# A change to a kernel

A Trainium2 kernel in Tile for eight cores. Each change is traced through the code before it is run; then its result is given, and at the end why.

## The inputs

From the reference program:

~~~python
kernel_name = 'mk_adaln_ffn_d2_seqx_r4_6e4a70'
~~~

The reference program's inputs, by name, type and shape, before any split over the cores:

~~~text
x: bfloat16 [64, 64, 256]
cond_512: bfloat16 [64, 128]
L0_cond_weight: bfloat16 [256, 256]
L0_cond_bias: bfloat16 [256]
L0_cond_affine_w: bfloat16 [256, 128]
L0_cond_affine_b: bfloat16 [256]
L0_ffn_w1: bfloat16 [1024, 256]
L0_ffn_conv_w: bfloat16 [1024, 1, 3]
L0_ffn_conv_b: bfloat16 [1024]
L0_ffn_w2: bfloat16 [256, 1024]
L1_cond_W_dec: bfloat16 [128, 7710]
L1_cond_b_dec: bfloat16 [7710]
L1_cond_V: bfloat16 [30, 256]
L1_ffn_W_fc: bfloat16 [1024, 256]
L1_ffn_ln_w: bfloat16 [1024]
L1_ffn_ln_b: bfloat16 [1024]
L1_ffn_W_proj: bfloat16 [256, 1024]
~~~

## The kernel

This version passes the check below. Lines that stand in the diff are not repeated here, as marked.

~~~python
# ... lines 1 to 3 stand in the diff
from concourse import mybir
from concourse.kernels.custom_comms.operand import get_peer_info
from concourse.libnrt import ArmIdentity, PhysicalAddress
A = mybir.AluOpType
AF = mybir.ActivationFunctionType
DT = mybir.dt
BF, F32, F16, I16 = DT.bfloat16, DT.float32, DT.float16, DT.int16
PSUM = bass.MemoryType.PSUM
POOL, SP = mybir.EngineType.Pool, mybir.EngineType.SP
# ... lines 13 to 19 stand in the diff
        arm = ArmIdentity(k, n=NARMS)
        table[(arm.node_id_4, arm.logical)] = arm.pa
    return table
def kernel(tc: tile.TileContext, ins: dict, outs: list) -> None:
    nc = tc.nc
    out = outs[0]
    v, s, g, pe = nc.vector, nc.scalar, nc.gpsimd, nc.tensor
    ranks = _ranks()
    PE_, ACT, DVE = mybir.EngineType.PE, mybir.EngineType.Activation, mybir.EngineType.DVE
    with (
        tc.tile_pool(name="const", bufs=1) as cp,
        tc.tile_pool(name="work", bufs=2) as wp,
        tc.tile_pool(name="pf", bufs=2, space=PSUM) as pf,
        tc.tile_pool(name="pc", bufs=2, space=PSUM) as pc,
# ... lines 34 to 39 stand in the diff
        def bank(pool, shape, dt=F32):
            per = 512 if dt == F32 else 1024
            n = int(np.prod(shape[1:]))
            assert n <= per
            t = pool.tile([128, per], dt, name=pool.name)[0:shape[0], 0:n]
            if len(shape) == 3:
                t = t.rearrange("p (a b) -> p a b", b=shape[2])
            elif len(shape) == 4:
                t = t.rearrange("p (a b c) -> p a b c", b=shape[2], c=shape[3])
            return t
        aff = T([128, 2, 128], BF, "aff")
# ... lines 51 to 143 stand in the diff
        wsq = T([128, 2, 256], BF, "wsq")
        st = T([128, 2, 8], F32, "st")
        st2 = T([128, 2, 8], BF, "st2")
# ... lines 147 to 173 stand in the diff
                pe.matmul(p[:, oc, :], lhsT=wsq[:, cc, oc * 128:(oc + 1) * 128], rhs=st2[:, cc, :], start=cc == 0, stop=cc == 1)
        dsq = T([128, 2, 8], F32, "dsq")
# ... lines 176 to 228 stand in the diff
            am = wp.tile([128, 2], F32, name="am")
            v.tensor_reduce(am[:], y[:], mybir.AxisListType.X, A.max, apply_absolute_value=True)
            v.tensor_scalar(am[:], am[:], 1.0 / 127, 256.0 / 127, A.mult, A.min)
            v.tensor_scalar(am[:], am[:], 1e-5 / 127, None, A.max)
# ... lines 233 to 255 stand in the diff
        def ffn1(n):
            h, jj = n // 4, n % 4
# ... lines 258 to 264 stand in the diff
                v.tensor_copy(dst, src)
            else:
                s.copy(dst, src)
        def conv(n):
            h, jj = n // 4, n % 4
            p = bank(pc, [128, 2, 256])
            for i in range(2):
                j = 2 * jj + i
                for k in range(3):
                    pe.matmul(p[:, i, :].rearrange("p (b q) -> p b q", q=64), lhsT=diag[:, j, k, :], rhs=hpad[:, j, 4 * h:4 * h + 4, k:k + 64], start=k == 0, stop=k == 2)
            for i in range(2):
                j = 2 * jj + i
                s.activation(hs[h][:, j, :], p[:, i, :], AF.Silu, bias=cbf[:, j:j + 1])
        def htr(n):
            h, jj = n // 4, n % 4
            if jj == 0:
                hT[h] = [bank(ph, [128, 1024], BF) for _ in range(2)]
            for t in range(2):
                for i in range(2):
                    j = 2 * jj + i
                    pe.transpose(hT[h][t][:, j * 128:(j + 1) * 128], hs[h][:, j, t * 128:(t + 1) * 128], ident[:])
        def hmax(n):
            h, jj = n // 4, n % 4
            if jj % 2:
                for t in range(2):
                    v.tensor_reduce(amh[h][:, t, jj // 2:jj // 2 + 1], hT[h][t][:, (jj - 1) * 256:(jj + 1) * 256], mybir.AxisListType.X, A.max, apply_absolute_value=True)
        hq, am2 = {}, {}
        def hquant(h):
            am = wp.tile([128, 2], F32, name="amx")
            v.tensor_tensor(am[:], amh[h][:, :, 0], amh[h][:, :, 1], A.max)
            v.tensor_scalar(am[:], am[:], 1.0 / 127, 1e-5 / 127, A.mult, A.max)
            sc = wp.tile([128, 2], F32, name="sch")
            v.reciprocal(sc[:], am[:])
            am2[h] = am
            for t in range(2):
# ... lines 300 to 350 stand in the diff
            for k in range(30):
                pe.matmul(p[:, k, :], lhsT=wv[:, cc, k, :], rhs=condT[:], start=True, stop=True)
            v.tensor_tensor(U[:, cc, :, 0:30].rearrange("p b k -> p k b"), p, bdec[:, cc, :].unsqueeze(2).to_broadcast([128, 30, 8]), A.add)
        def umat2():
            p = bank(pm, [30, 8])
            pe.matmul(p, lhsT=wdec[:, 7680:7710], rhs=condT[:], start=True, stop=True)
# ... lines 357 to 366 stand in the diff
        x1T = T([128, 2, 4, 128], BF, "x1T")
        zT = T([128, 4, 128], BF, "zT")
        qTs, s2s = {}, {}
        def hqT(t):
            pt = bank(pm, [128, 8, 128], F16)
            for j in range(8):
                pe.transpose(pt[:, j, :], hq[t][:, j * 128:(j + 1) * 128], identh[:])
            qT = wp.tile([128, 8, 128], BF, name="qT")
            v.tensor_scalar(qT[:], pt, -1536.0, 127.0, A.add, A.min)
            qTs[t] = qT
# ... lines 377 to 386 stand in the diff
            pt = bank(pm, [128, 2, 128], BF)
            for cc in range(2):
                pe.transpose(pt[:, cc, :], x1[:, t, cc * 128:(cc + 1) * 128], ident[:])
            v.tensor_copy(x1T[:, :, t, :], pt)
        def zmat(t):
            p = bank(pm, [128, 2, 64])
            for i in range(2):
                for cc in range(2):
                    pe.matmul(p[:, i, :], lhsT=U[:, cc, 2 * t + i, :], rhs=x1T[:, cc, t, i * 64:(i + 1) * 64], start=cc == 0, stop=cc == 1)
            v.tensor_tensor(zT[:, t, :].rearrange("k (b s) -> k b s", s=64), p, u256[:, 2 * t:2 * t + 2].unsqueeze(2).to_broadcast([128, 2, 64]), A.add)
        gt = T([128, 4, 8, 128], BF, "gt")
        g2 = T([128, 4, 8, 128], BF, "g2")
        o = T([128, 4, 256], BF, "o")
        pP, rs, nm = {}, {}, {}
        def fc(t):
            for a in range(2):
# ... lines 403 to 418 stand in the diff
            v.scalar_tensor_tensor(msq[:], nmu[:], nmu[:], lneps[:], A.mult, A.subtract)
            var = wp.tile([128, 1], F32, name="var")
            v.scalar_tensor_tensor(var[:], q, 2.0 ** -10, msq[:], A.mult, A.subtract)
            rstd = wp.tile([128, 1], F32, name="rstd")
            g.tensor_tensor(rstd[:], var[:], mhalf[:], A.pow)
# ... lines 424 to 539 stand in the diff
~~~

## The check

Each version is built for the chip and then run in the instruction-level simulator with its race detector on. The run must end, and the outputs must be finite and agree with the reference within bounds. A version can fail by a data race, a semaphore race, a deadlock, NaN or inf, wrong values, a read of memory that it has not written, or a refusal by the build. The simulator fills memory that was never written with NaN and refuses most reads of bytes that still belong to an earlier tile. Tile gives a tile its slot at its first write; tiles of one tag take their slots in the order in which the code first writes them, while other ready work may be reordered; a deadlock over slots is found when the kernel is built.

## Change 1, to the kernel above

~~~diff
--- before.py
+++ after.py
@@ -1,3 +1,4 @@
+import contextlib
 import numpy as np
 import concourse.bass as bass
 import concourse.tile as tile
@@ -13,7 +14,16 @@
 NARMS = 256
 def input_shard_spec():
     b = ("core_a", "core_b", "hbm")
-    return {"x": (b, None, None), "cond_512": (b, None)}
+    return {
+        "x": (b, None, None),
+        "cond_512": (b, None),
+        "L0_ffn_w1": (b, None),
+        "L0_ffn_w2": (None, b),
+        "L1_ffn_W_fc": (b, None),
+        "L1_ffn_W_proj": (None, b),
+        "L1_ffn_ln_w": (b,),
+        "L1_ffn_ln_b": (b,),
+    }
 def _ranks():
     table = {}
     for k in range(NARMS):
@@ -34,6 +44,7 @@
         tc.tile_pool(name="ph", bufs=2, space=PSUM) as ph,
         tc.tile_pool(name="pm", bufs=2, space=PSUM) as pm,
         tc.manual_schedule(engines={PE_, ACT, DVE, POOL, SP}),
+        contextlib.ExitStack() as es,
     ):
         def T(shape, dt, name):
             return cp.tile(shape, dt, name=name)
@@ -51,93 +62,124 @@
         cond = T([8, 128], BF, "cond")
         wt = T([128, 2, 256], BF, "wt")
         x = T([128, 4, 256], BF, "x")
-        w1 = T([128, 8, 256], BF, "w1")
-        w2 = T([128, 2, 1024], BF, "w2")
-        wfc = T([128, 8, 256], BF, "wfc")
-        wpj = T([128, 2, 1024], BF, "wpj")
+        wsh = [T([128, 256], BF, f"wsh{i}") for i in range(4)]
         wdec = T([128, 7710], BF, "wdec")
         V = T([30, 256], BF, "V")
-        cw = T([128, 24], BF, "cw")
+        cw = T([128, 8, 3], BF, "cw")
         cb = T([128, 8], BF, "cb")
-        lnw = T([128, 8], BF, "lnw")
-        lnb = T([128, 8], BF, "lnb")
+        lnw = T([128, 1], BF, "lnw")
+        lnb = T([128, 1], BF, "lnb")
         affb = T([128, 2], BF, "affb")
         biasB = T([128, 256], BF, "biasB")
         bdec = T([128, 2, 30], BF, "bdec")
         bdec2 = T([30, 1], BF, "bdec2")
-        w1src = ins["L0_ffn_w1"][:, :].rearrange("(p j) c -> p j c", p=128)
-        xsrc = ins["x"][:, :, :].rearrange("b s c -> (b s) c").rearrange("(t p) c -> p t c", p=128)
+        landm = [T([1, 8, n], F32, f"landm{n}") for n in (1, 3)]
+        land1 = T([128, 8, 256], BF, "land1")
+        land2 = T([128, 8, 256], BF, "land2")
+        land3 = T([128, 8, 642], BF, "land3")
+        land = [T([128, 8, 256], BF, f"dst{t}") for t in range(4)]
+        junk = T([128, 512], BF, "junk")
+        epsd = T([128, 1], F32, "epsd")
+        cc_ = es.enter_context(tc.collective(
+            replica_groups=[list(range(8))],
+            shared_outs=[l[:] for l in [*landm, land1, land2, land3, *land]], sems=9))
+        nc.sync.dma_start(wsh[0][:], ins["L0_ffn_w1"][:, :])
+        s.dma_start(aff[:], ins["L0_cond_affine_w"][:, :].rearrange("(j p) w -> p j w", p=128))
         nc.sync.dma_start(cond[:], ins["cond_512"][:, :])
-        nc.sync.dma_start(aff[:], ins["L0_cond_affine_w"][:, :].rearrange("(j p) w -> p j w", p=128))
         s.dma_start(wt[:], ins["L0_cond_weight"][:, :].rearrange("(j p) c -> p j c", p=128))
-        nc.sync.dma_start(w1[:, 0:4, :], w1src[:, 0:4, :])
-        s.dma_start(w1[:, 4:8, :], w1src[:, 4:8, :])
-        nc.sync.dma_start(x[:], xsrc)
-        nc.sync.dma_start(w2[:], ins["L0_ffn_w2"][:, :].rearrange("(d p) h -> p d h", p=128))
-        nc.sync.dma_start(wfc[:], ins["L1_ffn_W_fc"][:, :].rearrange("(p j) c -> p j c", p=128))
-        nc.sync.dma_start(wpj[:], ins["L1_ffn_W_proj"][:, :].rearrange("(d p) h -> p d h", p=128))
-        nc.sync.dma_start(wdec[:], ins["L1_cond_W_dec"][:, :])
+        nc.sync.dma_start(x[:], ins["x"][:, :, :].rearrange("b s c -> (b s) c").rearrange("(t p) c -> p t c", p=128))
+        nc.sync.dma_start(wsh[1][:].rearrange("p (d h) -> p d h", d=2), ins["L0_ffn_w2"][:, :].rearrange("(d p) h -> p d h", p=128))
+        nc.sync.dma_start(wsh[2][:], ins["L1_ffn_W_fc"][:, :])
+        nc.sync.dma_start(wsh[3][:].rearrange("p (d h) -> p d h", d=2), ins["L1_ffn_W_proj"][:, :].rearrange("(d p) h -> p d h", p=128))
+        nc.sync.dma_start(wdec[:, 0:3840], ins["L1_cond_W_dec"][:, 0:3840])
+        nc.sync.dma_start(wdec[:, 3840:7710], ins["L1_cond_W_dec"][:, 3840:7710])
         nc.sync.dma_start(V[:], ins["L1_cond_V"][:, :])
         nc.sync.dma_start(bdec[:], ins["L1_cond_b_dec"][0:7680].rearrange("(c p k) -> p c k", p=128, k=30))
         nc.sync.dma_start(bdec2[:], ins["L1_cond_b_dec"][7680:7710].rearrange("(p o) -> p o", o=1))
-        nc.sync.dma_start(lnw[:], ins["L1_ffn_ln_w"][:].rearrange("(p j) -> p j", p=128))
-        nc.sync.dma_start(lnb[:], ins["L1_ffn_ln_b"][:].rearrange("(p j) -> p j", p=128))
+        nc.sync.dma_start(lnw[:], ins["L1_ffn_ln_w"][:].rearrange("(p o) -> p o", o=1))
+        nc.sync.dma_start(lnb[:], ins["L1_ffn_ln_b"][:].rearrange("(p o) -> p o", o=1))
         ident = T([128, 128], BF, "ident")
         identh = T([128, 128], F16, "identh")
         onesf = T([128, 128], F32, "onesf")
-        onesb = T([128, 1], BF, "onesb")
+        onesb = T([128, 128], BF, "onesb")
         mhalf = T([128, 1], F32, "mhalf")
         lneps = T([128, 1], F32, "lneps")
-        epsd = T([128, 1], F32, "epsd")
-        junk = T([128, 2048], BF, "junk")
-        hot = T([8, 512], BF, "hot")
+        hot = T([8, 8, 64], BF, "hot")
         Vp = T([128, 2, 128], BF, "Vp")
         U = T([128, 2, 8, 128], BF, "U")
         u256 = T([128, 8], F32, "u256")
         hpad = T([128, 8, 8, 66], BF, "hpad")
         diag = T([128, 8, 3, 128], BF, "diag")
-        W = T([128, 8, 257], BF, "W")
+        pay = T([128, 642], BF, "pay")
+        v.memset(junk[:], 0.0)
         v.memset(epsd[:], 1e-8)
         g.memset(ident[:], 0.0)
         g.affine_select(out=ident[:], in_=ident[:], compare_op=A.not_equal, fill=1.0, base=0, pattern=[[-1, 128]], channel_multiplier=1)
-        s.activation(junk[:, 0:1], epsd[:], AF.Sqrt)
+        s.activation(junk[0:1, 0:1], epsd[0:1, :], AF.Sqrt)
         g.dma_start(affb[:], ins["L0_cond_affine_b"][:].rearrange("(j p) -> p j", p=128))
-        g.dma_start(cw[:], ins["L0_ffn_conv_w"][:, :, :].rearrange("(p j) o k -> p (j o k)", p=128))
+        g.dma_start(cw[:], ins["L0_ffn_conv_w"][:, :, :].rearrange("(j p) o k -> p j (o k)", p=128))
         g.dma_start(biasB[:], ins["L0_cond_bias"][:].rearrange("(o c) -> o c", o=1).to_broadcast([128, 256]))
-        g.dma_start(cb[:], ins["L0_ffn_conv_b"][:].rearrange("(p j) -> p j", p=128))
-        v.memset(onesf[:], 2.0 ** -18)
+        g.dma_start(cb[:], ins["L0_ffn_conv_b"][:].rearrange("(j p) -> p j", p=128))
+        v.memset(onesf[:], 1.0)
         v.memset(onesb[:], 1.0)
         v.memset(mhalf[:], -0.5)
         v.memset(lneps[:], 1e-5)
         v.memset(hpad[:].rearrange("p j b s -> p (j b) s")[:, :, 0:66:65], 0.0)
         v.memset(Vp[:], 0.0)
-        v.memset(U[:], 0.0)
         v.memset(u256[:], 0.0)
-        v.memset(W[:, :, 256:257], 1.0)
-        g.memset(hot[:], 1.0)
-        g.affine_select(out=hot[:], in_=hot[:], compare_op=A.is_ge, fill=0.0, base=0, pattern=[[1, 512]], channel_multiplier=-64)
-        g.affine_select(out=hot[:], in_=hot[:], compare_op=A.is_ge, fill=0.0, base=63, pattern=[[-1, 512]], channel_multiplier=64)
-        g.affine_select(
-            out=diag[:].rearrange("p j k q -> p (j k) q"), in_=cw[:].unsqueeze(2).to_broadcast([128, 24, 128]),
-            compare_op=A.is_equal, fill=0.0, base=0, pattern=[[0, 24], [-1, 128]], channel_multiplier=1)
-        absacc = T([128, 16], F32, "absacc")
-        def abspart(w, i):
-            s.activation(junk[:, 0:int(np.prod(w.shape[1:]))], w, AF.Abs, accum_out=absacc[:, i:i + 1])
-        def mean(i0, n, name, op, eps):
-            ps = bank(pm, [128, 1])
-            for i in range(n):
-                pe.matmul(ps, lhsT=onesf[:], rhs=absacc[:, i0 + i:i0 + i + 1], start=i == 0, stop=i == n - 1)
-            m = T([128, 1], F32, name + "m")
-            r = T([128, 1], F32, name + "r")
-            v.tensor_scalar(m[:], ps, eps, None, op)
-            v.reciprocal(r[:], m[:])
-            return m, r
-        def quant(eng, dst, w, r, tmp):
-            eng.tensor_scalar(tmp, w, r, None if eng is v else 0.0, A.mult, *(() if eng is v else (A.add,)))
-            if eng is v:
-                eng.tensor_scalar(dst, tmp, -1.0, 1.0, A.max, A.min)
-            else:
-                eng.tensor_scalar(dst, tmp, 1.0, -1.0, A.min, A.max)
+        v.memset(pay[:, 384:385], 1.0)
+        v.memset(pay[:, 641:642], 0.0)
+        def warm(pool, n):
+            p = bank(pool, [128, 512])
+            for _ in range(n):
+                pe.matmul(p, lhsT=junkw[:], rhs=junk[:], start=True, stop=True)
+        junkw = T([128, 128], BF, "junkw")
+        v.memset(junkw[:], 0.0)
+        warm(pc, 4)
+        def diag_part(j0, j1):
+            n = (j1 - j0) * 3
+            g.affine_select(
+                out=diag[:, j0:j1].rearrange("p j k q -> p (j k) q"), in_=cw[:, j0:j1].rearrange("p j k -> p (j k)").unsqueeze(2).to_broadcast([128, n, 128]),
+                compare_op=A.is_equal, fill=0.0, base=0, pattern=[[0, n], [-1, 128]], channel_multiplier=1)
+        absacc = T([128, 4], F32, "absacc")
+        msend = T([128, 4], F32, "msend")
+        ms = T([128, 4], F32, "ms")
+        mr = T([128, 4], F32, "mr")
+        junk2 = T([128, 256], BF, "junk2")
+        def shard_abs(i):
+            s.activation(junk2[:], wsh[i][:], AF.Abs, accum_out=absacc[:, i:i + 1])
+        def send_mean(k):
+            i0, n = ((0, 1), (1, 3))[k]
+            p = bank(pm, [128, n])
+            pe.matmul(p, lhsT=onesf[:], rhs=absacc[:, i0:i0 + n], start=True, stop=True)
+            s.mul(msend[:, i0:i0 + n], p, 2.0 ** -18)
+            cc_.remote_dma_broadcast_einops(landm[k][:], msend[0:1, i0:i0 + n], remote_sem=cc_.sems[k], repeat="R p f -> S p R f")
+            cc_.wait_inc(cc_.sems[k], 16, acquire=[landm[k][:]])
+        def recv_mean(k):
+            i0, n = ((0, 1), (1, 3))[k]
+            p = bank(pm, [128, 8 * n])
+            pe.matmul(p, lhsT=onesf[0:1, :], rhs=landm[k][:].rearrange("p r n -> p (r n)"), start=True, stop=True)
+            v.tensor_reduce(ms[:, i0:i0 + n], p.rearrange("p (r n) -> p n r", n=n), mybir.AxisListType.X, A.add)
+            v.tensor_scalar(ms[:, k:k + 1], ms[:, k:k + 1], 1e-5, None, A.max)
+            if k:
+                v.tensor_scalar(ms[:, 2:4], ms[:, 2:4], 1e-6, None, A.add)
+            v.reciprocal(mr[:, i0:i0 + n], ms[:, i0:i0 + n])
+        qi4 = T([128, 4, 256], I16, "qi4")
+        q4 = T([128, 4, 256], BF, "q4")
+        def shard_quant(i):
+            v.tensor_scalar(qi4[:, i, :], wsh[i][:], mr[:, i:i + 1], None, A.mult)
+            v.tensor_scalar(q4[:, i, :], qi4[:, i, :], -1.0, 1.0, A.max, A.min)
+        def shard_tr(i):
+            p = bank(pm, [128, 2, 128], BF)
+            for d in range(2):
+                pe.transpose(p[:, d, :], q4[:, i, d * 128:(d + 1) * 128], ident[:])
+            return p.rearrange("p d q -> p (d q)")
+        w1s = T([128, 256], BF, "w1s")
+        w2s = T([128, 256], BF, "w2s")
+        fs = T([128, 2, 128], BF, "fs")
+        def share(k, dst, src):
+            cc_.remote_dma_broadcast_einops(dst[:], src[:], remote_sem=cc_.sems[k], repeat="R p f -> S p R f")
+            cc_.wait_inc(cc_.sems[k], 16, acquire=[dst[:]])
         affT = T([128, 2, 128], BF, "affT")
         condT = T([128, 8], BF, "condT")
         wT = T([128, 2, 256], BF, "wT")
@@ -147,27 +189,33 @@
         affbf = T([128, 2], F32, "affbf")
         cbf = T([128, 8], F32, "cbf")
         gain = float(1.0 / np.sqrt(128).astype(np.float32))
+        shard_abs(0)
         p = bank(pm, [128, 8], BF)
         pe.transpose(p, cond[:], ident[0:8, 0:8])
         v.tensor_copy(condT[:], p)
+        v.tensor_copy(hot[:], ident[0:8, 0:8].unsqueeze(2).to_broadcast([8, 8, 64]))
+        v.tensor_copy(identh[:], ident[:])
+        send_mean(0)
+        diag_part(0, 2)
         p = bank(pm, [128, 2, 128], BF)
         for j in range(2):
             pe.transpose(p[:, j, :], aff[:, j, :], ident[:])
         v.tensor_copy(affT[:], p)
-        v.tensor_copy(identh[:], ident[:])
         p2 = bank(pf, [128, 2, 256], BF)
         for cc in range(2):
             for oc in range(2):
                 pe.transpose(p2[:, cc, oc * 128:(oc + 1) * 128], wt[:, oc, cc * 128:(cc + 1) * 128], ident[:])
-        v.tensor_copy(wT[:], p2)
+        s.copy(wT[:], p2)
+        v.tensor_copy(affbf[:], affb[:])
         p = bank(pm, [128, 2, 8])
         for j in range(2):
             pe.matmul(p[:, j, :], lhsT=affT[:, j, :], rhs=condT[:], start=True, stop=True)
-        v.tensor_copy(affbf[:], affb[:])
         for j in range(2):
             v.tensor_scalar(st[:, j, :], p[:, j, :], gain, affbf[:, j:j + 1], A.mult, A.add)
         v.tensor_tensor(st2[:], st[:], st[:], A.mult)
         v.tensor_tensor(wsq[:], wT[:], wT[:], A.mult)
+        recv_mean(0)
+        shard_quant(0)
         p = bank(pm, [128, 2, 8])
         for oc in range(2):
             for cc in range(2):
@@ -176,53 +224,50 @@
         dcoT = T([128, 2, 8], BF, "dcoT")
         dco = T([8, 2, 128], BF, "dco")
         s.activation(dsq[:], p, AF.Sqrt, bias=epsd[:])
-        abspart(w1[:, 0:4, :], 0)
-        abspart(w1[:, 4:8, :], 1)
-        s.activation(junk[:, 0:1], epsd[:], AF.Silu)
+        xmT = T([128, 2, 8, 64], BF, "xmT")
+        def xm_half(h):
+            p = bank(pf, [128, 2, 2, 128], BF)
+            for cc in range(2):
+                for i in range(2):
+                    pe.transpose(p[:, cc, i, :], x[:, 2 * h + i, cc * 128:(cc + 1) * 128], ident[:])
+            for cc in range(2):
+                v.tensor_tensor(xmT[:, cc, 4 * h:4 * h + 4, :], p[:, cc].rearrange("p t (b s) -> p (t b) s", s=64), st[:, cc, 4 * h:4 * h + 4].unsqueeze(2).to_broadcast([128, 4, 64]), A.mult)
+        py, D = [], []
+        def xw_half(h):
+            p = bank(ph, [128, 2, 256])
+            py.append(p)
+            for i in range(2):
+                t = 2 * h + i
+                for cc in range(2):
+                    pe.matmul(p[:, i, :], lhsT=xmT[:, cc, 2 * t:2 * t + 2, :].rearrange("p b s -> p (b s)"), rhs=wT[:, cc, :], start=cc == 0, stop=cc == 1)
+        def d_half(h):
+            p = bank(pc, [128, 2, 256])
+            D.append(p)
+            for i in range(2):
+                t = 2 * h + i
+                pe.matmul(p[:, i, :], lhsT=hot[:].rearrange("b c s -> b (c s)")[:, t * 128:(t + 1) * 128], rhs=dco[:].rearrange("b o c -> b (o c)"), start=True, stop=True)
+        xm_half(0)
         with nc.allow_low_precision(reason="bf16 matmul operand"):
             v.reciprocal(dcoT[:], dsq[:])
         p = bank(pm, [8, 2, 128], BF)
         for oc in range(2):
             pe.transpose(p[:, oc, :], dcoT[:, oc, :], ident[:])
         v.tensor_copy(dco[:], p)
-        xmT = T([128, 2, 8, 64], BF, "xmT")
-        for cc in range(2):
-            p = bank(pf, [128, 4, 128], BF)
-            for t in range(4):
-                pe.transpose(p[:, t, :], x[:, t, cc * 128:(cc + 1) * 128], ident[:])
-            v.tensor_tensor(xmT[:, cc], p.rearrange("p t (b s) -> p (t b) s", s=64), st[:, cc, :].unsqueeze(2).to_broadcast([128, 8, 64]), A.mult)
-        q1i = T([128, 8, 256], I16, "q1i")
-        q1 = T([128, 8, 256], BF, "q1")
-        w1T = T([128, 2, 8, 128], BF, "w1T")
-        m1, r1 = mean(0, 2, "w1", A.max, 1e-5)
-        D = [bank(pc, [128, 2, 256]) for _ in range(2)]
-        for t in range(4):
-            pe.matmul(D[t // 2][:, t % 2, :], lhsT=hot[:, t * 128:(t + 1) * 128], rhs=dco[:].rearrange("b o c -> b (o c)"), start=True, stop=True)
-        Ds = T([128, 4, 256], F32, "Ds")
-        for h in range(2):
-            s.copy(Ds[:, 2 * h:2 * h + 2, :], D[h])
-        py = []
-        for h in range(2):
-            p = bank(ph, [128, 2, 256])
-            py.append(p)
-            for i in range(2):
-                t = 2 * h + i
-                for cc in range(2):
-                    pe.matmul(p[:, i, :], lhsT=xmT[:, cc, 2 * t:2 * t + 2, :].rearrange("p b s -> p (b s)"), rhs=wT[:, cc, :], start=cc == 0, stop=cc == 1)
-        def w1_half(a):
-            quant(v, q1[:, 4 * a:4 * a + 4, :], w1[:, 4 * a:4 * a + 4, :], r1[:], q1i[:, 4 * a:4 * a + 4, :])
-            p = bank(pf, [128, 2, 4, 128], BF)
-            for j in range(4):
-                for cc in range(2):
-                    pe.transpose(p[:, cc, j, :], q1[:, 4 * a + j, cc * 128:(cc + 1) * 128], ident[:])
-            s.copy(w1T[:, :, 4 * a:4 * a + 4, :], p)
+        s.copy(w1s[:], shard_tr(0))
+        share(2, land1, w1s)
+        xw_half(0)
+        d_half(0)
         xq = T([128, 4, 256], BF, "xq")
         xqT = T([128, 2, 4, 128], BF, "xqT")
         ys = {}
+        Ds = T([128, 4, 256], F32, "Ds")
         def y_half(h):
             y = wp.tile([128, 2, 256], F32, name="y")
-            v.tensor_tensor(y[:], py[h], Ds[:, 2 * h:2 * h + 2, :], A.mult)
-            (v if h == 0 else g).tensor_tensor(y[:], y[:], biasB[:].unsqueeze(1).to_broadcast([128, 2, 256]), A.add)
+            s.copy(Ds[:, 2 * h:2 * h + 2, :], D[h])
+            for i in range(2):
+                v.tensor_tensor(y[:, i, :], py[h][:, i, :], Ds[:, 2 * h + i, :], A.mult)
+            for i in range(2):
+                (v if h == 0 else g).tensor_tensor(y[:, i, :], y[:, i, :], biasB[:], A.add)
             ys[h] = y
         def xq_half(h):
             y = ys[h]
@@ -233,23 +278,31 @@
             sc = wp.tile([128, 2], F32, name="sc")
             v.reciprocal(sc[:], am[:])
             sd = wp.tile([128, 2], F32, name="sd")
-            v.tensor_scalar(sd[:], am[:], m1[:], None, A.mult)
+            v.tensor_scalar(sd[:], am[:], ms[:, 0:1], None, A.mult)
             pt = bank(pm, [128, 2, 2, 128], BF)
+            qi = wp.tile([128, 2, 256], I16, name="qi")
+            for i in range(2):
+                v.tensor_scalar(qi[:, i, :], y[:, i, :], sc[:, i:i + 1], 127.0, A.mult, A.min)
             for i in range(2):
                 t = 2 * h + i
-                qi = wp.tile([128, 256], I16, name="qi")
-                v.tensor_scalar(qi[:], y[:, i, :], sc[:, i:i + 1], 127.0, A.mult, A.min)
-                v.tensor_scalar(xq[:, t, :], qi[:], -127.0, sd[:, i:i + 1], A.max, A.mult)
+                v.tensor_scalar(xq[:, t, :], qi[:, i, :], -127.0, sd[:, i:i + 1], A.max, A.mult)
                 for cc in range(2):
                     pe.transpose(pt[:, cc, i, :], xq[:, t, cc * 128:(cc + 1) * 128], ident[:])
             s.copy(xqT[:, :, 2 * h:2 * h + 2, :], pt)
-        w1_half(0)
+        for i in (1, 2, 3):
+            shard_abs(i)
         y_half(0)
+        send_mean(1)
+        diag_part(2, 5)
+        xm_half(1)
+        xw_half(1)
+        d_half(1)
         xq_half(0)
-        w1_half(1)
+        recv_mean(1)
         y_half(1)
+        diag_part(5, 8)
         v.tensor_copy(cbf[:], cb[:])
-        abspart(w2[:], 2)
+        s.activation(junk[0:1, 0:1], epsd[0:1, :], AF.Silu)
         Fp, Cp, hT = {}, {}, {}
         hs = [T([128, 8, 256], BF, f"hs{h}") for h in range(2)]
         amh = [T([128, 2, 4], F32, f"amh{h}") for h in range(2)]
@@ -258,7 +311,7 @@
             p = bank(pf, [128, 2, 256])
             for i in range(2):
                 for cc in range(2):
-                    pe.matmul(p[:, i, :], lhsT=w1T[:, cc, 2 * jj + i, :], rhs=xqT[:, cc, 2 * h:2 * h + 2, :].rearrange("p t q -> p (t q)"), start=cc == 0, stop=cc == 1)
+                    pe.matmul(p[:, i, :], lhsT=land1[:, 2 * jj + i, cc * 128:(cc + 1) * 128], rhs=xqT[:, cc, 2 * h:2 * h + 2, :].rearrange("p t q -> p (t q)"), start=cc == 0, stop=cc == 1)
             dst = hpad[:, 2 * jj:2 * jj + 2, 4 * h:4 * h + 4, 1:65]
             src = p.rearrange("p i (b q) -> p i b q", q=64)
             if h == 0:
@@ -300,51 +353,32 @@
                 q = wp.tile([128, 1024], F16, name=f"hq{t}")
                 v.tensor_scalar(q[:], hT[h][t], sc[:, t:t + 1], 1536.0, A.mult, A.add)
                 hq[2 * h + t] = q
-        q2i = T([128, 2, 1024], I16, "q2i")
-        q2 = T([128, 2, 1024], BF, "q2")
-        w2T = T([128, 8, 256], BF, "w2T")
-        pT = T([128, 8, 256], BF, "pT")
-        fT = T([128, 2, 8, 128], BF, "fT")
-        G = T([128, 1024], BF, "G")
         B = T([128, 256], F32, "B")
         C = T([128, 256], F32, "C")
-        qpi = T([128, 2, 1024], I16, "qpi")
-        qp = T([128, 2, 1024], BF, "qp")
-        qfi = T([128, 8, 256], I16, "qfi")
-        qf = T([128, 8, 256], BF, "qf")
-        def colT(q, dst, jj, eng):
-            qv = q[:].rearrange("r d (p j) -> r d j p", j=8)
-            p = bank(pm, [128, 4, 2, 128], BF)
-            for i in range(4):
-                for d in range(2):
-                    pe.transpose(p[:, i, d, :], qv[:, d, 4 * jj + i, :], ident[:])
-            d_ = dst[:, 4 * jj:4 * jj + 4, :].rearrange("p i (d q) -> p i d q", d=2)
-            if eng is v:
-                v.tensor_copy(d_, p)
-            else:
-                s.copy(d_, p)
-        def fcT(jj, eng):
-            p = bank(pm, [128, 2, 4, 128], BF)
-            for j in range(4):
-                for cc in range(2):
-                    pe.transpose(p[:, cc, j, :], qf[:, 4 * jj + j, cc * 128:(cc + 1) * 128], ident[:])
-            if eng is v:
-                v.tensor_copy(fT[:, :, 4 * jj:4 * jj + 4, :], p)
-            else:
-                s.copy(fT[:, :, 4 * jj:4 * jj + 4, :], p)
-        def vT():
+        def prep_w2():
+            shard_quant(1)
+            s.copy(w2s[:], shard_tr(1))
+            share(3, land2, w2s)
+        def prep_fc():
             p = bank(pm, [128, 2, 30], BF)
             for cc in range(2):
                 pe.transpose(p[:, cc, :], V[:, cc * 128:(cc + 1) * 128], ident[0:30, 0:30])
             v.tensor_copy(Vp[:, :, 0:30], p)
-        def gmat(half, eng):
-            p = bank(pm, [128, 512])
+            shard_quant(2)
+            s.copy(fs[:].rearrange("p d q -> p (d q)"), shard_tr(2))
+            p = bank(pm, [128, 128])
             for cc in range(2):
-                pe.matmul(p, lhsT=Vp[:, cc, :], rhs=fT[:, cc, 4 * half:4 * half + 4, :].rearrange("p j q -> p (j q)"), start=cc == 0, stop=cc == 1)
-            if eng is v:
-                v.tensor_copy(G[:, half * 512:(half + 1) * 512], p)
-            else:
-                s.copy(G[:, half * 512:(half + 1) * 512], p)
+                pe.matmul(p, lhsT=Vp[:, cc, :], rhs=fs[:, cc, :], start=cc == 0, stop=cc == 1)
+            s.copy(pay[:, 0:128], p)
+        lnf = T([128, 2], F32, "lnf")
+        def prep_proj():
+            shard_quant(3)
+            v.tensor_copy(lnf[:, 0:1], lnw[:])
+            v.tensor_copy(lnf[:, 1:2], lnb[:])
+            p = shard_tr(3)
+            v.tensor_scalar(pay[:, 128:384], p, lnf[:, 0:1], None, A.mult)
+            v.tensor_scalar(pay[:, 385:641], p, lnf[:, 1:2], None, A.mult)
+            share(4, land3, pay)
         wv = wdec[:, 0:7680].rearrange("w (c i k) -> w c k i", c=2, k=30)
         def umat(cc):
             p = bank(pm, [128, 30, 8])
@@ -357,10 +391,10 @@
             bd2f = T([30, 1], F32, "bd2f")
             v.tensor_copy(bd2f[:], bdec2[:])
             v.tensor_scalar(u256[0:30, :], p, bd2f[:], None, A.add)
-        def bvec(vec, dst):
+        def bvec(c0, dst):
             p = bank(pm, [128, 256])
             for j in range(8):
-                pe.matmul(p, lhsT=vec[:, j:j + 1].to_broadcast([128, 128]), rhs=pT[:, j, :], start=j == 0, stop=j == 7)
+                pe.matmul(p, lhsT=onesb[:], rhs=land3[:, j, c0:c0 + 256], start=j == 0, stop=j == 7)
             v.tensor_copy(dst[:], p)
         x1 = T([128, 4, 256], BF, "x1")
         x1c = T([128, 4, 256], F32, "x1c")
@@ -377,10 +411,10 @@
         def ffn2(t):
             p = bank(pm, [128, 256])
             for j in range(8):
-                pe.matmul(p, lhsT=qTs[t][:, j, :], rhs=w2T[:, j, :], start=j == 0, stop=j == 7)
+                pe.matmul(p, lhsT=qTs[t][:, j, :], rhs=land2[:, j, :], start=j == 0, stop=j == 7)
             if t % 2 == 0:
                 s2 = wp.tile([128, 2], F32, name="s2")
-                v.tensor_scalar(s2[:], am2[t // 2][:], m2[:], None, A.mult)
+                v.tensor_scalar(s2[:], am2[t // 2][:], ms[:, 1:2], None, A.mult)
                 s2s[t // 2] = s2
             v.scalar_tensor_tensor(x1[:, t, :], p, s2s[t // 2][:, t % 2:t % 2 + 1], x[:, t, :], A.mult, A.add)
         def x1tr(t):
@@ -403,16 +437,16 @@
                 p = bank(pc if a else pf, [128, 4, 128])
                 for i in range(4):
                     j = 4 * a + i
-                    pe.matmul(p[:, i, :], lhsT=G[:, j * 128:(j + 1) * 128], rhs=zT[:, t, :], start=True, stop=True)
+                    pe.matmul(p[:, i, :], lhsT=land3[:, j, 0:128], rhs=zT[:, t, :], start=True, stop=True)
                 s.activation(gt[:, t, 4 * a:4 * a + 4, :], p, AF.Gelu)
                 v.tensor_tensor(g2[:, t, 4 * a:4 * a + 4, :], gt[:, t, 4 * a:4 * a + 4, :], gt[:, t, 4 * a:4 * a + 4, :], A.mult)
         def proj(t):
             p = bank(ph, [128, 272])
             for j in range(8):
-                pe.matmul(p[:, 0:257], lhsT=gt[:, t, j, :], rhs=W[:, j, :], start=j == 0, stop=j == 7)
+                pe.matmul(p[:, 0:257], lhsT=gt[:, t, j, :], rhs=land3[:, j, 128:385], start=j == 0, stop=j == 7)
             q = bank(pm, [128, 1])
             for j in range(8):
-                pe.matmul(q, lhsT=g2[:, t, j, :], rhs=onesb[:], start=j == 0, stop=j == 7)
+                pe.matmul(q, lhsT=g2[:, t, j, :], rhs=onesb[:, 0:1], start=j == 0, stop=j == 7)
             nmu = wp.tile([128, 1], F32, name="nmu")
             v.tensor_scalar(nmu[:], p[:, 256:257], -(2.0 ** -10), None, A.mult)
             msq = wp.tile([128, 1], F32, name="msq")
@@ -424,116 +458,98 @@
             e = wp.tile([128, 256], F32, name="e")
             v.scalar_tensor_tensor(e[:], B[:], nmu[:], p[:, 0:256], A.mult, A.add)
             v.scalar_tensor_tensor(o[:, t, :], e[:], rstd[:], x1c[:, t, :], A.mult, A.add)
-        land = [T([128, 8, 256], BF, f"land{t}") for t in range(4)]
         rows = out[:, :, :].rearrange("b s c -> (b s) c").rearrange("(r t p) c -> p r t c", t=4, p=128)
-        with tc.collective(replica_groups=[list(range(8))], shared_outs=[l[:] for l in land], sems=4) as cc_:
-            def send(t):
-                for arm in tc.SwitchCoreId([POOL], n=NARMS):
-                    r, node = arm.logical % 8, arm.node_id_4
-                    base = arm.logical - r
-                    root = ranks[(node, base)]
-                    if r:
-                        peer = get_peer_info(arm.pa, root)
-                        cc_.remote_dma(land[t][:, r, :], o[:, t, :], remote_sem=cc_.sems[t], pid=peer.peer_pid,
-                                       routing_id=peer.peer_routing_id, dma_engine_mask=peer.peer_dma_mask)
-                    else:
-                        if t == 0:
-                            cc_.wait_entry_barrier(synchronizes=[l[:] for l in land])
-                        inc = sum(get_peer_info(ranks[(node, base + q)], arm.pa).peer_dma_mask.bit_count() for q in range(1, 8))
-                        cc_.wait_inc(cc_.sems[t], inc, acquire=[land[t][:]])
-            def store(t):
-                for arm in tc.SwitchCoreId([SP], n=NARMS):
-                    if arm.logical % 8 == 0:
-                        nc.sync.dma_start(rows[:, 0, t, :], o[:, t, :])
-                        nc.sync.dma_start(rows[:, 1:8, t, :], land[t][:, 1:8, :])
-            ffn1(0)
-            ffn1(1)
-            conv(0)
-            m2, r2 = mean(2, 1, "w2", A.max, 1e-5)
-            quant(g, q2[:], w2[:], r2[:], q2i[:])
-            xq_half(1)
-            ffn1(2)
-            conv(1)
-            htr(0)
-            abspart(wfc[:, 0:4, :], 3)
-            ffn1(3)
-            conv(2)
-            htr(1)
-            hmax(1)
-            abspart(wfc[:, 4:8, :], 4)
-            conv(3)
-            htr(2)
-            ffn1(4)
-            mf, rf = mean(3, 2, "wf", A.add, 1e-6)
-            quant(g, qf[:], wfc[:], rf[:], qfi[:])
-            htr(3)
-            hmax(3)
-            ffn1(5)
-            conv(4)
-            hquant(0)
-            colT(q2, w2T, 0, v)
-            colT(q2, w2T, 1, s)
-            ffn1(6)
-            conv(5)
-            htr(4)
-            hqT(0)
-            abspart(wpj[:, 0, :], 5)
-            ffn1(7)
-            conv(6)
-            htr(5)
-            hmax(5)
-            hqT(1)
-            abspart(wpj[:, 1, :], 6)
-            ffn2(0)
-            conv(7)
-            htr(6)
-            mp, rp = mean(5, 2, "wp", A.add, 1e-6)
-            quant(g, qp[:], wpj[:], rp[:], qpi[:])
-            ffn2(1)
-            htr(7)
-            hmax(7)
-            s.activation(junk[:, 0:1], epsd[:], AF.Gelu)
-            hquant(1)
-            x1tr(0)
-            hqT(2)
-            x1tr(1)
-            umat(0)
-            hqT(3)
-            umat(1)
-            umat2()
-            ffn2(2)
-            ffn2(3)
-            zmat(0)
-            zmat(1)
-            x1tr(2)
-            x1tr(3)
-            vT()
-            fcT(0, v)
-            fcT(1, s)
-            gmat(0, v)
-            gmat(1, s)
-            zmat(2)
-            zmat(3)
-            fc(0)
-            colT(qp, pT, 0, v)
-            colT(qp, pT, 1, v)
-            g.tensor_tensor(W[:, :, 0:256], pT[:], lnw[:].unsqueeze(2).to_broadcast([128, 8, 256]), A.mult)
-            bvec(lnw, B)
-            bvec(lnb, C)
-            for t in range(4):
-                g.tensor_tensor(x1c[:, t, :], x1[:, t, :], C[:], A.add)
-            fc(1)
-            proj(0)
-            send(0)
-            store(0)
-            fc(2)
-            proj(1)
-            send(1)
-            store(1)
-            fc(3)
-            proj(2)
-            send(2)
-            store(2)
-            proj(3)
-            send(3)
-            store(3)
+        def send(t):
+            for arm in tc.SwitchCoreId([POOL], n=NARMS):
+                r, node = arm.logical % 8, arm.node_id_4
+                base = arm.logical - r
+                root = ranks[(node, base)]
+                if r:
+                    peer = get_peer_info(arm.pa, root)
+                    cc_.remote_dma(land[t][:, r, :], o[:, t, :], remote_sem=cc_.sems[5 + t], pid=peer.peer_pid,
+                                   routing_id=peer.peer_routing_id, dma_engine_mask=peer.peer_dma_mask)
+                else:
+                    if t == 0:
+                        cc_.wait_entry_barrier(synchronizes=[l[:] for l in land])
+                    inc = sum(get_peer_info(ranks[(node, base + q)], arm.pa).peer_dma_mask.bit_count() for q in range(1, 8))
+                    cc_.wait_inc(cc_.sems[5 + t], inc, acquire=[land[t][:]])
+        def store(t):
+            for arm in tc.SwitchCoreId([SP], n=NARMS):
+                if arm.logical % 8 == 0:
+                    nc.sync.dma_start(rows[:, 0, t, :], o[:, t, :])
+                    nc.sync.dma_start(rows[:, 1:8, t, :], land[t][:, 1:8, :])
+        umat(0)
+        g.memset(U[:, :, :, 30:128], 0.0)
+        ffn1(0)
+        ffn1(1)
+        conv(0)
+        xq_half(1)
+        prep_w2()
+        ffn1(2)
+        conv(1)
+        htr(0)
+        prep_fc()
+        ffn1(3)
+        conv(2)
+        htr(1)
+        hmax(1)
+        prep_proj()
+        conv(3)
+        htr(2)
+        ffn1(4)
+        htr(3)
+        hmax(3)
+        ffn1(5)
+        conv(4)
+        hquant(0)
+        umat(1)
+        umat2()
+        ffn1(6)
+        conv(5)
+        htr(4)
+        hqT(0)
+        ffn1(7)
+        conv(6)
+        htr(5)
+        hmax(5)
+        hqT(1)
+        ffn2(0)
+        conv(7)
+        htr(6)
+        ffn2(1)
+        htr(7)
+        hmax(7)
+        s.activation(junk[0:1, 0:1], epsd[0:1, :], AF.Gelu)
+        hquant(1)
+        x1tr(0)
+        hqT(2)
+        x1tr(1)
+        hqT(3)
+        zmat(0)
+        zmat(1)
+        ffn2(2)
+        ffn2(3)
+        fc(0)
+        bvec(128, B)
+        bvec(385, C)
+        for t in range(4):
+            g.tensor_tensor(x1c[:, t, :], x1[:, t, :], C[:], A.add)
+        x1tr(2)
+        x1tr(3)
+        fc(1)
+        zmat(2)
+        zmat(3)
+        proj(0)
+        send(0)
+        store(0)
+        fc(2)
+        proj(1)
+        send(1)
+        store(1)
+        fc(3)
+        proj(2)
+        send(2)
+        store(2)
+        proj(3)
+        send(3)
+        store(3)
~~~

### Trace

1. The diff, in order.
   - `input_shard_spec` splits w1 and W_fc by rows, w2 and W_proj by columns, and ln_w and ln_b by elements.
   - `contextlib.ExitStack` opens the collective early, with 9 shared outputs and `sems=9`.
   - The four full weights become `wsh[0..3]` [128,256]; landings `landm`, `land1..3` and `land` are added.
   - cw, cb, lnw and lnb change layout. `hot`, `onesb`, `onesf`, `pay`, `junk` and the `warm` matmuls are new or changed.
   - `send_mean`/`recv_mean`, `shard_quant`/`shard_tr` and `share` replace the local quantisers, through pool `pm`.
   - `xm_half`, `xw_half`, `d_half` and `y_half` split the front end over pf, ph and pc.
   - ffn1, ffn2, fc, proj and bvec read the landings. The tail is reordered, and the sends move to `sems[5 + t]`.

2. Shard shapes. w1 is [1024,256], so a core holds [128,256]. w2 is [256,1024] split by columns, giving [256,128], loaded as `"(d p) h -> p d h"` into 2×128 columns of `wsh[1]`. W_fc and W_proj match these two. The lns give 128 elements for a [128,1] tile. All fit.

3. Does the hidden unit numbering stay consistent? Formerly unit = 8p+j; now rank r holds units 128r..128r+127, so unit = 128j+p. The cw load uses `"(j p) o k -> p j (o k)"` and cb uses `"(j p) -> p j"`. `diag_part(0, 2)`, `(2, 5)` and `(5, 8)` cover j 0..7 with 6, 9 and 9 rows. The first `conv` needs j=0,1 and the last needs 6,7; all are written earlier. Consistent.

4. The means. `shard_abs(i)` fills absacc column i. `onesf` is now 1.0, so the matmul gives the shard total in every row, and `s.mul(..., 2.0 ** -18)` divides by 1024·256. Row 0 goes to `landm[k]` [1,8,n]. In `recv_mean`, K=1 with `onesf[0:1, :]` copies 8n values to 128 rows, and the reduce over r yields n sums.
   - k=0: column 0 takes max with 1e-5.
   - k=1: column 1 takes max with 1e-5, and columns 2:4 add 1e-6.

   These are the old rules for w1, w2, wfc and wpj. `mr[:, i:i+1]` exists before `shard_quant(i)`: 0 after `recv_mean(0)`, 1..3 after `recv_mean(1)`.

5. Transposed shards. `shard_tr` gives p[q, d, u] = q4[u, d·128+q].
   - w1: `land1[:, j, cc*128:(cc+1)*128]` is [c, unit], right as lhsT.
   - w2: q4 is [256-row index within d, d, h], so its transpose gives [h, d·128+row]; ffn2 uses `land2[:, j, :]` as [h, 256].
   - wfc: `fs` is [c, d, unit], and Vpᵀ·fs gives [k, unit] in `pay[:, 0:128]`; fc takes `land3[:, j, 0:128]` as lhsT against zT.

   Each contracts the right axis.

6. Is every byte of `pay` written before its broadcast? Columns 0:128 come from `prep_fc`, 128:384 and 385:641 from `prep_proj`, 384 is memset to 1.0 and 641 to 0.0. That is 642 in all. `proj` reads 128:385, whose column 256 is the ones column, as old W had. `bvec(128, B)` sums lnw·pT over units with a ones matrix, and `bvec(385, C)` does so with lnb. These equal the old products.

7. U lost its whole memset. `umat(0)` and `umat(1)` write 0:30 for cc 0 and 1, and `g.memset(U[:, :, :, 30:128], 0.0)` covers the rest, all before `zmat(0)`. u256 is still zeroed whole. No unwritten byte is read. `warm` reads `junkw` and `junk`, both memset before the call; `hot` comes from the identity, with hot[b,c,s] = 1 where b = c.

8. Can the in-order schedule jam on PSUM slots? There are four pools of two banks, 8 in all.
   - pc: warm 0, D0 1, D1 0, conv(0) 1, conv(1) 0. D0 is copied in `y_half(0)` and D1 in `y_half(1)`, before either conv.
   - ph: py0, py1, then hT[0]'s pair at `htr(0)`, after `y_half(1)`. hT[1] starts at `htr(4)`, after `hquant(0)` has read hT[0]. `proj(0)` follows `hquant(1)`.
   - pm: each tile is consumed before the second following one, the last being `q` in proj.
   - pf: p2 is copied before `xm_half(1)`.

   Every release precedes, in program order, the write that needs it.

9. Work tiles with two slots. qT: `hqT(2)` comes after `ffn2(0)` and `hqT(3)` after `ffn2(1)`, so slots are free. `ys` holds two y tiles, h=0 and 1. `qi` is now [128,2,256], one per half. No third live copy exists.

10. Semaphores. `sems[0]`, `[1]` carry the means, `[2]`, `[3]`, `[4]` the shares and `[5..8]` the outputs: nine, one use each, so no two of these uses fill one count. Each `wait_inc(..., 16, acquire=...)` names the landing that is read next. Could one core wait for a send that another issues only after its own wait? All eight run the same order: send 0, wait 0, share 2, means 1, shares 3, 4. Each send depends only on earlier program lines, so no cycle appears.

11. Does the late entry barrier still guard `land`? `wait_entry_barrier(synchronizes=[l[:] for l in land])` stays in the root arm at t=0. The land tiles have distinct names in a bufs=1 pool and nothing writes them earlier. Whether the broadcasts take the same barrier implicitly lies in the library, and the Trainium skill does not say. The printed lines show no second writer to any landing.

12. Are broadcast sources rewritten in flight? `w1s`, `w2s` and `pay` are each complete before their share and untouched later. `msend` column 0 and columns 1:4 are disjoint.

13. Legality and space. GpSimd's new operands (diag, U, y, x1c) are in SBUF, as the Trainium skill's PSUM page requires; VectorE takes at most one PSUM tensor input everywhere, with Ds copied to SBUF first. SBUF use falls: many 4 KiB weight and quant tiles go, against 4+4+10 KiB of new landings. A search for stale names (`G`, `W`, `m2`, `w1T`, `pT`, `quant`) finds no reader left.

14. Weighing: no printed line yields a fault. The riskiest new access is PE's read of `land1` in `ffn1(0)`, closed by `cc_.wait_inc(cc_.sems[k], 16, acquire=[dst[:]])`; what remains uncertain is the library's broadcast count and its entry barrier. The forecast is a pass.

Verdict before the run: it passes the check (chance of passing: 72 in 100).

### Result

The version passed the check.

## Why change 1 passed

A near version deadlocked:

~~~text
concourse.bass_interp.DeadlockException: Deadlock detected!
Tile land1_138 (needed by I-144, InstRemoteDMABroadcastHostgenTriggerAnt from kernel.py::83) is waiting for a slot of tag 'land1' (without tag= or offset=, a tile's tag is its name) of pool 'const' (bufs=1); all of that tag's slots are held by land1_134.
Tile land2_139 (needed by I-144, InstRemoteDMABroadcastHostgenTriggerAnt from kernel.py::83) is waiting for a slot of tag 'land2' (without tag= or offset=, a tile's tag is its name) of pool 'const' (bufs=1); all of that tag's slots are held by land2_135.
[cut]
~~~

From that version to this one:

~~~diff
--- before.py
+++ after.py
@@ -78,5 +78,5 @@
         land2 = T([128, 8, 256], BF, "land2")
         land3 = T([128, 8, 642], BF, "land3")
-        land = [T([128, 8, 256], BF, f"land{t}") for t in range(4)]
+        land = [T([128, 8, 256], BF, f"dst{t}") for t in range(4)]
         junk = T([128, 512], BF, "junk")
         epsd = T([128, 1], F32, "epsd")
~~~

The version holds because every landing tile in the `const` pool has its own name. `T` passes `name=name` to `cp.tile`, that pool has `bufs=1`, and without `tag=` or `offset=` a tile's tag is its name, as the near version's message says. Tiles of one tag share the pool's slots, so two landings with one name would compete for one slot.

The easiest place to break this is `land = [T([128, 8, 256], BF, f"dst{t}") for t in range(4)]`. It stands after `land1`, `land2` and `land3`. With `f"land{t}"` the list would make names land0 to land3, and three of them would repeat the share landings. The near version did that, and the build stopped: "Tile land1_138 ... is waiting for a slot of tag 'land1'", held by `land1_134`. The same was reported for `land2_139` and `land2_135`. The clash for land3 is likely, as the message is cut.

Both members of each pair stand in one collective's `shared_outs`, and the message says I-144, a remote broadcast, needs the second tiles. The first ones still held the slots then. With `dst0` to `dst3` no tag repeats, so no tile waits. The single changed line is the whole difference between the two runs. The near version gives no program, so nothing of it reaches a chip.

The trace in hindsight. The forecast was right. Its conclusions stand, but two details are false. Step 1 lists `land` among the added landings, while the diff moves those four tiles up from the tail and renames them from `f"land{t}"` to `f"dst{t}"`, so the rename was not noticed. Step 13 calls diag, y and x1c new operands of GpSimd, though the version before already used them there; of its four only the memset of U is new. The decisive fact, distinct names for the landings, appears only in step 11: "The land tiles have distinct names in a bufs=1 pool". That is true (`dst0` to `dst3` beside `land1` to `land3`), but it is said in passing, and step 14 named a different riskiest access, the read of `land1` in `ffn1(0)`. Step 8 asked about slots only for PSUM and step 9 only for `wp`, so the one-slot `const` tags got no test of their own. Step 11 left the entry barrier to the library and step 14 left the broadcast count open; the simulator run met no fault in either.

To carry over. When a change adds tiles to a `bufs=1` pool, expand the names that an f-string produces in a loop and compare them with the names already in that pool, since without `tag=` or `offset=` a tile's tag is its name and both tiles would need the one slot.
